# Second batch's normalised activations: transposed through an on-chip staging tile into a DRAM scratch, reloaded by chunk parts at the batch turn, with a single projection staging tile and a new unit order

A Trainium2 kernel in raw Bass, reviewed for correctness before it was run.

## The reference

~~~python
import numpy as np
import jax
import jax.numpy as jnp
def _softmax(x, axis=-1):
    return jax.nn.softmax(x, axis=axis)
def _gelu(x):
    return jax.nn.gelu(x, approximate=True)
def _silu(x):
    return jax.nn.silu(x)
def _sigmoid(x):
    return jax.nn.sigmoid(x)
def _layernorm(x, axis=-1, eps=1e-05):
    m = jnp.mean(x, axis=axis, keepdims=True)
    v = jnp.var(x, axis=axis, keepdims=True)
    return (x - m) / jnp.sqrt(v + eps)
def _scatter_add(tgt, idx, src, axis=0):
    return tgt.at[idx].add(src)
def _segment_sum(src, seg, n):
    return jax.ops.segment_sum(src, seg, n)
kernel_name = 'mk_sandwich_d1_jaxref_r2_2c6d74'
def setup_inputs(seed: int=0):
    np.random.seed(seed)
    _w = jnp.asarray
    def _L0_attn_setup():
        import jax, jax.numpy as jnp
        import numpy as np
        NUM_HEADS = 16
        key = jax.random.key(seed)
        ks = jax.random.split(key, 9)
        B, S, D = (2, 1024, 1024)
        scale = 1.0 / np.sqrt(D).astype(np.float32)
        x = jax.random.normal(ks[0], (B, S, D), jnp.float32)
        wq = jax.random.normal(ks[1], (D, D), jnp.float32) * scale
        wk = jax.random.normal(ks[2], (D, D), jnp.float32) * scale
        wv = jax.random.normal(ks[3], (D, D), jnp.float32) * scale
        wo = jax.random.normal(ks[4], (D, D), jnp.float32) * scale
        bq = jax.random.normal(ks[5], (D,), jnp.float32) * 0.02
        bk = jax.random.normal(ks[6], (D,), jnp.float32) * 0.02
        bv = jax.random.normal(ks[7], (D,), jnp.float32) * 0.02
        bo = jax.random.normal(ks[8], (D,), jnp.float32) * 0.02
        return {'x': x, 'wq': wq, 'bq': bq, 'wk': wk, 'bk': bk, 'wv': wv, 'bv': bv, 'wo': wo, 'bo': bo}
    _L0_attn_in = _L0_attn_setup()
    def _L0_ffn_setup():
        import jax, jax.numpy as jnp
        import numpy as np
        B, T, D = (4, 512, 1024)
        N, S, H = (8, 8, 8)
        ETA = 1.0
        key = jax.random.key(seed)
        ks = jax.random.split(key, 9)
        return {'x': jax.random.normal(ks[0], (B, T, D), jnp.float32), 'select_weight': jax.random.normal(ks[1], (N, D, S), jnp.float32) / D, 'select_mean_diff': jax.random.normal(ks[2], (N, D), jnp.float32) / D, 'imp_center': jax.random.normal(ks[3], (N,), jnp.float32), 'imp_slope': jax.random.normal(ks[4], (N,), jnp.float32) * 5.0, 'lora_update': jax.random.normal(ks[5], (N, D, H), jnp.float32) * 0.02, 'lora_degen': jax.random.normal(ks[6], (N, D, H), jnp.float32) * 0.02, 'bias_w': jax.random.normal(ks[7], (N, D), jnp.float32) * 0.02, 'debias_w': jax.random.normal(ks[8], (N, D), jnp.float32) * 0.02}
    _L0_ffn_in = _L0_ffn_setup()
    _d = {'L0_attn_x': _L0_attn_in['x'], 'L0_attn_wq': _L0_attn_in['wq'], 'L0_attn_bq': _L0_attn_in['bq'], 'L0_attn_wk': _L0_attn_in['wk'], 'L0_attn_bk': _L0_attn_in['bk'], 'L0_attn_wv': _L0_attn_in['wv'], 'L0_attn_bv': _L0_attn_in['bv'], 'L0_attn_wo': _L0_attn_in['wo'], 'L0_attn_bo': _L0_attn_in['bo'], 'L0_ffn_select_weight': _L0_ffn_in['select_weight'], 'L0_ffn_select_mean_diff': _L0_ffn_in['select_mean_diff'], 'L0_ffn_imp_center': _L0_ffn_in['imp_center'], 'L0_ffn_imp_slope': _L0_ffn_in['imp_slope'], 'L0_ffn_lora_update': _L0_ffn_in['lora_update'], 'L0_ffn_lora_degen': _L0_ffn_in['lora_degen'], 'L0_ffn_bias_w': _L0_ffn_in['bias_w'], 'L0_ffn_debias_w': _L0_ffn_in['debias_w']}
    _x0 = _d['L0_attn_x']
    _d['L0_attn_x'] = jax.random.normal(jax.random.fold_in(jax.random.key(seed), 1), (2, 2048, 1024), dtype=_x0.dtype)
    del _x0
    return _d
def reference(L0_attn_x, L0_attn_wq, L0_attn_bq, L0_attn_wk, L0_attn_bk, L0_attn_wv, L0_attn_bv, L0_attn_wo, L0_attn_bo, L0_ffn_select_weight, L0_ffn_select_mean_diff, L0_ffn_imp_center, L0_ffn_imp_slope, L0_ffn_lora_update, L0_ffn_lora_degen, L0_ffn_bias_w, L0_ffn_debias_w):
    def _L0_attn_ref(x, wq, bq, wk, bk, wv, bv, wo, bo):
        import jax, jax.numpy as jnp
        import numpy as np
        NUM_HEADS = 16
        B, S, D = x.shape
        H = NUM_HEADS
        hd = D // H
        inv_sqrt_hd = jnp.float32(1.0 / np.sqrt(hd))
        q = (x @ wq.T + bq).reshape(B, S, H, hd)
        k = (x @ wk.T + bk).reshape(B, S, H, hd)
        v = (x @ wv.T + bv).reshape(B, S, H, hd)
        scores = jnp.einsum('bqhd,bkhd->bhqk', q, k) * inv_sqrt_hd
        causal = jnp.triu(jnp.ones((S, S), dtype=bool), k=1)
        scores = jnp.where(causal[None, None, :, :], -jnp.inf, scores)
        probs = jax.nn.softmax(scores, axis=-1)
        attn = jnp.einsum('bhqk,bkhd->bqhd', probs, v).reshape(B, S, D)
        return attn @ wo.T + bo
    def _L0_ffn_ref(x, select_weight, select_mean_diff, imp_center, imp_slope, lora_update, lora_degen, bias_w, debias_w):
        import jax, jax.numpy as jnp
        import numpy as np
        B, T, D = (4, 512, 1024)
        N, S, H = (8, 8, 8)
        ETA = 1.0
        x_diff = x[:, None, :, :] - select_mean_diff[None, :, None, :]
        x_diff = x_diff / jnp.linalg.norm(x_diff, axis=3, keepdims=True)
        cont = jnp.einsum('nds,bntd->bnts', select_weight, x_diff) ** 2
        score = cont.sum(axis=-1)
        gate = jax.nn.sigmoid(imp_slope[None, :, None] * (score - imp_center[None, :, None]))
        sel_scale = gate.max(axis=1)[..., None]
        sel_idx = gate.argmax(axis=1)
        debias = jnp.take(debias_w, sel_idx, axis=0)
        bias = jnp.take(bias_w, sel_idx, axis=0)
        upd = jnp.take(lora_update, sel_idx, axis=0)
        dgn = jnp.take(lora_degen, sel_idx, axis=0)
        x_debias = x - debias
        mod_x = jnp.einsum('btdh,btd->bth', upd, x_debias)
        degen_up = jnp.einsum('btdh,bth->btd', dgn, mod_x)
        mod_x_bias = ETA * (bias + degen_up)
        return (1.0 - sel_scale) * x + sel_scale * mod_x_bias
    x = L0_attn_x
    x = x + _layernorm(_L0_attn_ref(_layernorm(x, axis=-1), L0_attn_wq, L0_attn_bq, L0_attn_wk, L0_attn_bk, L0_attn_wv, L0_attn_bv, L0_attn_wo, L0_attn_bo), axis=-1)
    x = x + _layernorm(_L0_ffn_ref(_layernorm(x, axis=-1), L0_ffn_select_weight, L0_ffn_select_mean_diff, L0_ffn_imp_center, L0_ffn_imp_slope, L0_ffn_lora_update, L0_ffn_lora_degen, L0_ffn_bias_w, L0_ffn_debias_w), axis=-1)
    return x
_drawn_inputs = setup_inputs
def setup_inputs(seed=0):
    import zlib
    import numpy as np
    out = dict(_drawn_inputs(seed))
    spreads = {}
    factors = {'L0_attn_bq': 4.513, 'L0_attn_bk': 8.0, 'L0_ffn_debias_w': 5.239}
    for name, (base, spread) in spreads.items():
        noise = np.random.default_rng([zlib.crc32(name.encode()), seed]).standard_normal(out[name].shape)
        drawn = base * np.exp(spread * noise) if base else spread * noise
        out[name] = jnp.asarray(drawn.astype(out[name].dtype))
    for name, factor in factors.items():
        out[name] = (out[name] * factor).astype(out[name].dtype)
    return out
~~~

## The kernel before

This version passed the check below.

Parts that the change does not touch are left out, as marked.

~~~python
import math
from contextlib import ExitStack
import concourse.bass as bass
from concourse import mybir
ALU = mybir.AluOpType
ACT = mybir.ActivationFunctionType
F32 = mybir.dt.float32
F16 = mybir.dt.float16
BF16 = mybir.dt.bfloat16
AX_X = mybir.AxisListType.X
P = 128
B, S, D, H = 2, 2048, 1024, 16
HD = D // H
BH = B * H
KT = D // P
EPS = 1e-5
QT = S // P
N_EXP, N_SEL, N_LOW = 8, 8, 8
FF = N_EXP * N_SEL + N_EXP * N_LOW + N_EXP
LOWS = N_EXP * N_LOW
BIAS_HI, BIAS_LO = LOWS, LOWS + 32
X_SCALE, W_SCALE, QKV_SCALE, P_SCALE = 2.0 ** 4, 2.0 ** 8, 2.0 ** 3, 2.0 ** 8
LOG_P_SCALE = math.log(P_SCALE)
PROJ_UNSCALE = QKV_SCALE / (X_SCALE * W_SCALE)
SOFTMAX_SCALE = HD ** -0.5 / QKV_SCALE ** 2
OUT_UNSCALE = 1.0 / (QKV_SCALE * W_SCALE)
FFN_SCALE = 2.0 ** 12
DOTS_UNSCALE = 1.0 / (X_SCALE * FFN_SCALE)
PAIRS = BH // 2
HALF_PAIRS = PAIRS // B
HEADS = (slice(0, HD), slice(HD, P))
W_COLS = KT * P + P
CHUNK = 8
STEPS = []
# ... lines 35 to 37 left out
NSTEP = len(STEPS)
PER_ROUND = 3
N_ROUND = NSTEP // PER_ROUND
NTASK = 2 * NSTEP
LAG = 3
S_RING, P_RING, HL_RING, PT_RING = 3, 3, 6, 4
N_UNIT = 12
UNITS = {"start": [(m, c) for c in range(4) for m in "kqv"],
         "mid": [("k", 0), ("k", 1), ("k", 2), ("k", 3), ("q", 3), ("q", 0), ("v", 0), ("v", 1), ("v", 2), ("v", 3),
                 ("q", 1), ("q", 2)],
         "turn": [("k", 0), ("q", 0), ("v", 0), ("k", 1), ("q", 1), ("v", 1), ("k", 3), ("q", 3), ("k", 2), ("v", 3),
                  ("v", 2), ("q", 2)],
         "last": []}
UNITS["pre"] = UNITS["turn"]
KIND = {PAIRS - 1: "last", HALF_PAIRS - 2: "pre", HALF_PAIRS - 1: "turn"}
order_of = lambda p: UNITS["start" if p == 0 else KIND.get(p - 1, "mid")]
WHICH = {"q": 0, "k": 1, "v": 2}
ATOMS = {"q": KT, "k": KT, "v": 4 * KT}
STEPS_PER_UNIT = NSTEP // N_UNIT
last_step = lambda kind, m: STEPS_PER_UNIT * (1 + max(u for u, (n, c) in enumerate(UNITS[kind]) if n == m)) - 1
SPLITS = {kind: {1: "q", last_step(kind, "k") + 1: "k", last_step(kind, "v") + 1: "v"} for kind in ("mid", "pre", "turn")}
SPLITS["last"] = {}
LN_TILES = S // P
FREE_STEPS = [(p, i) for p in range(PAIRS) for i in range(1, NSTEP, PER_ROUND)][1:]
NORM_STEPS = {tile: FREE_STEPS[3 * tile:3 * tile + 3] for tile in range(LN_TILES)}
def norm_tiles(p, i, part):
    return [tile for tile, at in NORM_STEPS.items() if at[part] == (p, i)]
TURN_CHUNKS = [0, 1, 3, 2]
TURN_TILES = [4 * c + i for c in TURN_CHUNKS for i in range(4)]
TURN_STEPS = {"pre": {8 + 2 * i: i for i in range(8)}, "turn": {2 * i: 8 + i for i in range(8)}}
START_AT = [4 * (u // 3) + 6 + u % 3 for u in range(N_UNIT)]
FIRST_LATE = min(u for u in range(N_UNIT) if START_AT[u] >= LN_TILES)
def units_ending(kind, i):
    return [i // STEPS_PER_UNIT] if UNITS[kind] and i >= 0 and i % STEPS_PER_UNIT == STEPS_PER_UNIT - 1 else []
def attend_phase(nc, x, w_pairs, unit_in, mask_in, xn_scratch, o_scratch, arena, fin):
    with ExitStack() as ctx:
        sb = lambda name, shape, dt: ctx.enter_context(nc.sbuf_tensor(name, shape, dt))
        psum = lambda name: ctx.enter_context(nc.psum_tensor(name, [P, 512], F32))
        sem = lambda name: ctx.enter_context(nc.semaphore(name))
        xt = arena[:].rearrange("p (l k n) -> p l k n", l=2, k=KT)
        w_raw = sb("w_raw", [P, W_COLS], F32)
        w = sb("w", [P, 3, 2, KT * P], F16)
        bias_cols = sb("bias_cols", [P, 2], F32)
        bv_row = sb("bv_row", [P, P], F32)
        full = [sb(f"full{i}", [P, 512], F32) for i in range(2)]
        nat = [sb(f"nat{i}", [P, 4, S], F16) for i in range(2)]
        v = [sb(f"v{i}", [P, QT, 2, 2, HD + 2], F16) for i in range(2)]
        probs = [sb(f"probs{i}", [P, CHUNK * P], F32) for i in range(P_RING)]
        hl = [sb(f"hl{i}", [P, 2 * CHUNK * P], F16) for i in range(HL_RING)]
        pt = [sb(f"pt{i}", [P, 2 * CHUNK, P], F16) for i in range(PT_RING)]
        neg_max = sb("neg_max", [P, N_ROUND, 3, 2], F32)
        exp_bias = sb("exp_bias", [P, N_ROUND, 3, 2], F32)
        bias_min = sb("bias_min", [P, 2], F32)
        factor = sb("factor", [P, 2, 2], F32)
        o_part = sb("o_part", [P, 2, 2, HD + 1], F32)
        o_long = sb("o_long", [P, 2, HD + 1], F32)
        inv_long = sb("inv_long", [P, 2], F32)
        inv_short = sb("inv_short", [P, 2], F32)
        o_rows = sb("o_rows", [P, 2, 4, 2, HD], F32)
        o_hl = sb("o_hl", [P, 2, 2, 4, 2 * HD], F16)
        unit_rows = sb("unit_rows", [P, 2, P], BF16)
        mask = sb("mask", [P, 2, P], BF16)
        x_in = sb("x_in", [P, D], F32)
        xn = sb("xn", [P, 2 * D], F16)
        stats = sb("stats_a", [P, 2, 6], F32)
        moments = sb("moments_a", [P, 2], F32)
        var_eps = sb("var_eps_a", [P, 1], F32)
        rstd = sb("rstd_a", [P, 1], F32)
        eps = sb("eps_a", [P, 1], F32)
        minus_half = sb("minus_half_a", [P, 1], F32)
        s_ps = [ctx.enter_context(nc.psum_tensor(f"s_ps{i}", [P, CHUNK * P], F32)) for i in range(S_RING)]
        o_ps, u_ps = psum("o_ps"), psum("u_ps")
        o_acc = o_ps[:, 0:6 * (HD + 1)].rearrange("p (a h f) -> p a h f", a=3, h=2)
        consts_loaded = sem("consts_loaded_a")
        set_done = sem("set_done_a")
        pool_set = sem("pool_set")
        zeros_set = sem("zeros_set")
        xn_stored = sem("xn_stored")
        x_loaded = [sem(f"x_loaded{i}") for i in range(P_RING + 1)]
        stats_done = sem("stats_done_a")
        moments_done = sem("moments_done_a")
        var_done = sem("var_done_a")
        rstd_done = sem("rstd_done_a")
        x_norm_done = sem("x_norm_done")
        xn_hi_done = sem("xn_hi_done")
        xn_lo_done = sem("xn_lo_done")
        xt_done = [sem(f"xt_done{i}") for i in range(4)]
        w_loaded = sem("w_loaded")
        w_hi_done = sem("w_hi_done")
        w_lo_done = sem("w_lo_done")
        unit_done = sem("unit_done")
        full_done = sem("full_done")
        unit_hi_done = sem("unit_hi_done")
        unit_lo_done = sem("unit_lo_done")
        s_done = sem("s_done")
        max_done = sem("max_done")
# ... lines 134 to 173 left out
        def next_split(p, kind, i):
            m = SPLITS[kind].get(i)
            target = p + 1 if m == "q" else p + 2
            return (target, m) if m and target < PAIRS else None
        def units_before(p, needed):
            return N_UNIT * p + max(u for u, unit in enumerate(order_of(p)) if unit in needed) + 1
        def bank_of(p, u):
            return s_ps[S_RING - 1][:, 0:512] if p == 0 and u % 2 else u_ps[:]
        def dst_of(p, m, c, part):
            if m == "v":
                return v[p % 2][:, 4 * c:4 * c + 4, part, :, 0:HD]
            return nat[p % 2][:, 2 * WHICH[m] + part, c * 512:(c + 1) * 512]
        def shaped(m, tile):
            return tile[:].rearrange("p (t h f) -> p t h f", t=4, h=2) if m == "v" else tile[:]
        block = ctx.enter_context(nc.Block())
        @block.sync
        def _(sp):
            def load_x(tile, sem_, b, t):
                sp.dma_start(tile[:], x_view[b, t]).then_inc(sem_, 16)
            def transpose_x(n, i, source):
                tok = i * P
                sp.dma_start_transpose(xt.rearrange("p l k n -> p (l k) n")[:, :, tok:tok + P], source).then_inc(
                    xt_done[n % 4], 16)
            def load_weight(p, m):
                if weight_at(p, m) > 1:
                    sp.wait_ge(w_lo_done, weight_at(p, m) - 1)
                sp.dma_start(w_raw[:], w_pairs[p % HALF_PAIRS, WHICH[m]]).then_inc(w_loaded, 16)
            def transpose_probs(p, i):
                nb = STEPS[i][2]
                for h in range(2):
                    n = NTASK * p + 2 * i + h
                    if n >= PT_RING:
                        sp.wait_ge(pv_done, n - PT_RING + 1)
                    sp.wait_ge(p_lo_done, n + 1)
                    sp.dma_start_transpose(pt[n % PT_RING][:, 0:2 * nb, :], hl[n % HL_RING][:, 0:2 * nb * P]).then_inc(
                        pt_done[n % PT_RING], 16)
            def store_rows(p, half):
                cols = slice(p % HALF_PAIRS * P, (p % HALF_PAIRS + 1) * P)
                sp.wait_ge(o_lo_done, 2 * p + half + 1)
                for which in range(2):
                    first = min(STEPS[PER_ROUND * r + 2 * which][0] for r in range(4 * half, 4 * half + 4))
                    for part in range(2):
                        sp.dma_start(o_scratch[p // HALF_PAIRS, first:first + 4, :, part, cols].rearrange("t p c -> p t c"),
                                     o_hl[:, part, which]).then_inc(o_stored, 16)
            def body(p, kind):
                for i in range(NSTEP):
                    n = TURN_STEPS.get(kind, {}).get(i)
                    if n is not None:
                        tile = TURN_TILES[n]
                        sp.wait_ge(xn_stored, 16 * (tile + 1))
                        sp.wait_ge(unit_done, units_before(HALF_PAIRS - 1, [(m, tile // 4) for m in "qkv"]))
                        transpose_x(LN_TILES + n, tile, xn_scratch[tile])
                    for tile in norm_tiles(p, i - 1, 2):
                        sp.wait_ge(xn_lo_done, LN_TILES + tile + 1)
                        sp.dma_start(xn_scratch[tile], xn[:]).then_inc(xn_stored, 16)
                        if tile + 1 < LN_TILES:
                            load_x(x_in, x_loaded[P_RING], 1, tile + 1)
                    if p == 0 and i == 0:
                        load_x(x_in, x_loaded[P_RING], 1, 0)
                    step = step_of(p, i, kind)
                    if step:
                        transpose_probs(*step)
                    split = next_split(p, kind, i - 1)
                    if split:
# ... lines 238 to 245 left out
                    if kind == "last" and i == 0:
                        sp.wait_ge(unit_done, N_UNIT * PAIRS)
                        sp.wait_ge(s_done, NTASK * (PAIRS - 1))
                        sp.wait_ge(mix_set, 2)
                        for k in range(4):
                            sp.dma_start(wo_raw[k], fin["w_view"][k]).then_inc(wo_loaded[k], 16)
                        for tile, source in fin["loads"]:
                            sp.dma_start(tile, source).then_inc(fin_loaded, 16)
                    if kind == "last" and i >= 4 and i < KT:
                        sp.wait_ge(wo_lo_done, i - 3)
                        sp.dma_start(wo_raw[i % 4], fin["w_view"][i]).then_inc(wo_loaded[i % 4], 16)
                if kind == "last":
                    store_rows(p, 1)
            for i in range(P_RING):
                load_x(probs[i], x_loaded[i], 0, i)
            load_weight(0, "k")
            sp.dma_start(fin["ident"][:], fin["ident_in"]).then_inc(consts_loaded, 16)
            sp.dma_start(unit_rows[:], unit_in).then_inc(consts_loaded, 16)
            sp.dma_start(mask[:], mask_in).then_inc(consts_loaded, 16)
            for i in range(LN_TILES):
                sp.wait_ge(xn_lo_done, i + 1)
                transpose_x(i, i, hl[i % 4][:])
                if i + P_RING < LN_TILES:
                    load_x(probs[i % P_RING], x_loaded[i % P_RING], 0, i + P_RING)
                if i < 2:
                    load_weight(0, "vq"[i])
                if i == 3:
                    load_weight(1, "k")
            load_weight(1, "v")
            load_weight(1, "q")
            for i in range(LAG):
# ... lines 277 to 280 left out
        def _(pe):
            def scores(p, i):
                t, k0, nb, acc = STEPS[i]
                n = NTASK * p + 2 * i
                pe.wait_ge(unit_lo_done, units_before(p, [("q", t // 4)] + [("k", c) for c in range((k0 + nb + 3) // 4)]))
                if n >= S_RING - 1:
                    pe.wait_ge(exp_done, n + 2 - S_RING)
                rows, qk = slice(t * P, (t + 1) * P), nat[p % 2]
                q_hi, q_lo, k_hi, k_lo = range(4)
                for at in range(0, nb * P, 512):
                    end = min(nb * P, at + 512)
                    keys = slice(k0 * P + at, k0 * P + end)
                    diagonal = end == nb * P and k0 + nb == t + 1
                    for q, k in ((q_lo, k_hi), (q_hi, k_lo), (q_hi, k_hi)):
# ... lines 295 to 298 left out
                    if diagonal:
                        for part in range(2):
                            for h in range(2):
                                mm = nc.tensor.matmul(s_ps[(n + h) % S_RING][:, end - P:end], unit_rows[HEADS[h], part, :],
                                                      mask[HEADS[h], part, :], start=False, stop=(part == 1))
                mm.then_inc(s_done, 2)
            def times_v(p, i, h):
# ... lines 306 to 308 left out
                if h == 0:
                    pe.wait_ge(unit_lo_done, units_before(p, [("v", c) for c in range((k0 + nb + 3) // 4)]))
                pe.wait_ge(pt_done[n % PT_RING], 16 * (n // PT_RING + 1))
                if first and done >= 1:
# ... lines 313 to 322 left out
            def project(p, u, a0, a1):
                m, c = order_of(p)[u]
                bank = bank_of(p, u)
                hi, lo = (w[:, WHICH[m], part, :].rearrange("p (k n) -> p k n", k=KT) for part in range(2))
                if a0 == 0:
                    pe.wait_ge(w_lo_done, weight_at(p, m))
                    if p in (0, HALF_PAIRS):
                        tiles = 4 * (c + 1) if p == 0 else LN_TILES + 4 * (TURN_CHUNKS.index(c) + 1)
                        for i in range(4):
                            pe.wait_ge(xt_done[i], 4 * tiles)
                    free = N_UNIT * p + u if p >= 1 else u - 1
                    if free >= 1:
                        pe.wait_ge(full_done, free)
                for a in range(a0, a1):
# ... lines 337 to 348 left out
                    if last:
                        mm.then_inc(unit_done, 1)
            def body(p, kind):
                for i in range(NSTEP):
# ... lines 353 to 361 left out
            pe.wait_ge(consts_loaded, 48)
            for u in range(N_UNIT):
                project(0, u, 0, ATOMS[order_of(0)[u][0]])
            pe.wait_ge(set_done, 2)
            pe.wait_ge(full_done, N_UNIT)
            for i in range(LAG):
                scores(0, i)
            pairs(body)
        @block.vector
        def _(dve):
# ... lines 372 to 399 left out
                    nc.vector.tensor_scalar(bias_cols[:, WHICH[m]:WHICH[m] + 1], w_raw[:, KT * P:KT * P + 1], QKV_SCALE,
                                            None, ALU.mult)
                nc.vector.scalar_tensor_tensor(w[:, WHICH[m], 1, :], w_raw[:, 0:KT * P], W_SCALE, w[:, WHICH[m], 0, :],
                                               ALU.mult, ALU.subtract).then_inc(w_lo_done, 1)
            def unit_full(p, u):
                m, c = order_of(p)[u]
                bank = bank_of(p, u)
                dve.wait_ge(unit_done, N_UNIT * p + u + 1)
                dve.wait_ge(w_lo_done, weight_at(p, m))
                if N_UNIT * p + u >= 2:
                    dve.wait_ge(unit_lo_done, N_UNIT * p + u - 1)
                if m == "v":
                    nc.vector.scalar_tensor_tensor(full[u % 2][:].rearrange("p (t f) -> p t f", t=4),
                                                   bank.rearrange("p (t f) -> p t f", t=4), PROJ_UNSCALE,
                                                   bv_row[:].unsqueeze(1).broadcast_to([P, 4, P]), ALU.mult,
                                                   ALU.add).then_inc(full_done, 1)
                else:
                    nc.vector.tensor_scalar(full[u % 2][:], bank, PROJ_UNSCALE,
                                            bias_cols[:, WHICH[m]:WHICH[m] + 1], ALU.mult, ALU.add).then_inc(full_done, 1)
            def row_max(p, i):
                r, (t, k0, nb, acc) = i // PER_ROUND, STEPS[i]
                for h in range(2):
                    n = NTASK * p + 2 * i + h
                    dve.wait_ge(s_done, NTASK * p + 2 * i + 2)
                    nc.vector.tensor_reduce(neg_max[:, r, acc, h:h + 1], s_ps[n % S_RING][:, 0:nb * P], AX_X, ALU.max,
                                            negate=True).then_inc(max_done, 1)
                    dve.wait_ge(max_done, n + 1)
# ... lines 427 to 495 left out
            def body(p, kind):
                for i in range(NSTEP):
# ... lines 498 to 515 left out
                    for tile in norm_tiles(p, i, 1):
                        norm_apply(LN_TILES + tile, x_in)
                    for tile in norm_tiles(p, i, 2):
                        xn_low(LN_TILES + tile, x_in, xn)
                    if kind == "last":
                        if i == 0:
                            dve.wait_ge(unit_done, N_UNIT * PAIRS)
                            nc.vector.memset(fin["mix_w2"][:], 0.0).then_inc(mix_set, 1)
                            nc.vector.memset(fin["bias"][:], 0.0).then_inc(mix_set, 1)
# ... lines 525 to 537 left out
            norm_stats(0, probs[0], x_loaded[0], 0)
            for i in range(LN_TILES):
                norm_apply(i, probs[i % P_RING])
                if i + 1 < LN_TILES:
                    norm_stats(i + 1, probs[(i + 1) % P_RING], x_loaded[(i + 1) % P_RING], (i + 1) // P_RING)
                xn_low(i, probs[i % P_RING], hl[i % 4])
                if i < 3:
                    split_weight(0, "kvq"[i])
                for u in range(FIRST_LATE):
                    if i == START_AT[u]:
                        unit_full(0, u)
            for u in range(FIRST_LATE, N_UNIT):
                unit_full(0, u)
            split_weight(1, "k")
# ... lines 552 to 557 left out
        def _(act):
            def xn_high(i, tile, out):
                act.wait_ge(x_norm_done, i + 1)
                nc.scalar.activation(out[:, 0:D], tile[:], ACT.Copy, scale=X_SCALE).then_inc(xn_hi_done, 1)
            def split_weight(p, m):
                act.wait_ge(w_loaded, 16 * weight_at(p, m))
                if p >= 1:
                    act.wait_ge(unit_done, units_before(p - 1, [(m, c) for c in range(4)]))
                nc.scalar.activation(w[:, WHICH[m], 0, :], w_raw[:, 0:KT * P], ACT.Copy, scale=W_SCALE).then_inc(
                    w_hi_done, 1)
            def unit_high(p, u):
                m, c = order_of(p)[u]
                act.wait_ge(full_done, N_UNIT * p + u + 1)
                if m == "v" and p >= 2:
                    act.wait_ge(pv_done, NTASK * (p - 1))
                if m != "v" and p >= 2:
                    act.wait_ge(s_done, NTASK * (p - 1))
                nc.scalar.activation(dst_of(p, m, c, 0), shaped(m, full[u % 2]), ACT.Copy).then_inc(unit_hi_done, 1)
            def exponentials(p, i, h):
                r, (t, k0, nb, acc) = i // PER_ROUND, STEPS[i]
                n = NTASK * p + 2 * i + h
                act.wait_ge(bias_done, n + 1)
                if n >= P_RING:
                    act.wait_ge(p_lo_done, n - P_RING + 1)
                nc.scalar.activation(probs[n % P_RING][:, 0:nb * P], s_ps[n % S_RING][:, 0:nb * P], ACT.Exp,
                                     bias=exp_bias[:, r, acc, h:h + 1], scale=SOFTMAX_SCALE).then_inc(exp_done, 1)
                act.wait_ge(exp_done, n + 1)
                if n >= HL_RING:
                    old = n - HL_RING
                    act.wait_ge(pt_done[old % PT_RING], 16 * (old // PT_RING + 1))
                nc.scalar.activation(hl[n % HL_RING][:, 0:nb * P], probs[n % P_RING][:, 0:nb * P], ACT.Copy).then_inc(
                    p_hi_done, 1)
            def chunk_factors(p, r):
# ... lines 591 to 598 left out
            def rows_high(n):
# ... lines 600 to 603 left out
                nc.scalar.activation(o_hl[:, 0].rearrange("p w t c -> p (w t c)"),
                                     o_rows[:].rearrange("p w t h f -> p (w t h f)"), ACT.Copy).then_inc(o_hi_done, 1)
            def wo_high(k):
                act.wait_ge(wo_centered, k + 1)
                nc.scalar.activation(fin["w_hi"][:, k, :], wo_raw[k % 4], ACT.Copy).then_inc(wo_hi_done, 1)
            def body(p, kind):
                for i in range(NSTEP):
# ... lines 611 to 622 left out
                        split_weight(*split)
                    if i % PER_ROUND == 1:
                        chunk_factors(p, i // PER_ROUND)
                    if i == 13 or i == 1 and p > 0:
                        rows_high(2 * p + (0 if i == 13 else -1))
                    if kind == "last" and 2 <= i < 2 + KT:
                        wo_high(i - 2)
                    for tile in norm_tiles(p, i, 1):
                        if tile > 0:
                            act.wait_ge(xn_stored, 16 * tile)
                        xn_high(LN_TILES + tile, x_in, xn)
                if kind == "last":
                    rows_high(2 * p + 1)
            for i in range(LN_TILES):
                if i >= 4:
                    act.wait_ge(xt_done[i % 4], 16 * (i // 4))
                xn_high(i, probs[i % P_RING], hl[i % 4])
                if i < 3:
                    split_weight(0, "kvq"[i])
                for u in range(FIRST_LATE):
                    if i == START_AT[u]:
                        unit_high(0, u)
            for u in range(FIRST_LATE, N_UNIT):
                unit_high(0, u)
            split_weight(1, "k")
            for i in range(4):
                act.wait_ge(xt_done[i], 64)
            act.wait_ge(xn_lo_done, LN_TILES)
            for i in range(LAG):
                for h in range(2):
# ... lines 653 to 655 left out
            pairs(body)
        @block.gpsimd
        def _(pool):
            nc.gpsimd.memset(eps[:], EPS).then_inc(pool_set, 1)
            nc.gpsimd.memset(minus_half[:], -0.5).then_inc(pool_set, 1)
            pool.wait_ge(pool_set, 2)
            def norm_scale(i):
                pool.wait_ge(moments_done, i + 1)
                nc.gpsimd.tensor_tensor(var_eps[:], moments[:, 1:2], eps[:], ALU.add).then_inc(var_done, 1)
                pool.wait_ge(var_done, i + 1)
                nc.gpsimd.tensor_tensor(rstd[:], var_eps[:], minus_half[:], ALU.pow).then_inc(rstd_done, 1)
            def probs_low(p, i, h):
                n, w = NTASK * p + 2 * i + h, STEPS[i][2] * P
                pool.wait_ge(p_hi_done, n + 1)
                hi = hl[n % HL_RING][:, 0:w]
                nc.gpsimd.tensor_tensor(hl[n % HL_RING][:, w:2 * w], probs[n % P_RING][:, 0:w], hi,
                                        ALU.subtract).then_inc(p_lo_done, 1)
            def unit_low(p, u):
                m, c = order_of(p)[u]
                pool.wait_ge(unit_hi_done, N_UNIT * p + u + 1)
                nc.gpsimd.tensor_tensor(dst_of(p, m, c, 1), shaped(m, full[u % 2]), dst_of(p, m, c, 0),
                                        ALU.subtract).then_inc(unit_lo_done, 1)
            def long_rows(p, r):
                n = N_ROUND * p + r
                pool.wait_ge(inv_long_done, n + 1)
                if n >= 4:
                    pool.wait_ge(o_lo_done, n // 4)
                nc.gpsimd.tensor_tensor(o_rows[:, 0, STEPS[PER_ROUND * r][0] % 4], o_long[:, :, 0:HD],
                                        inv_long[:].unsqueeze(2).broadcast_to([P, 2, HD]), ALU.mult).then_inc(
                    long_done, 1)
            def rows_low(n):
                pool.wait_ge(o_hi_done, n + 1)
                hi, lo = (o_hl[:, part].rearrange("p w t c -> p (w t c)") for part in range(2))
                nc.gpsimd.tensor_tensor(lo, o_rows[:].rearrange("p w t h f -> p (w t h f)"), hi, ALU.subtract).then_inc(
                    o_lo_done, 1)
            def body(p, kind):
                for i in range(NSTEP):
# ... lines 693 to 704 left out
                    if i == 13 or i == 1 and p > 0:
                        rows_low(2 * p + (0 if i == 13 else -1))
                    for tile in norm_tiles(p, i, 0):
                        norm_scale(LN_TILES + tile)
                if kind == "last":
                    long_rows(p, N_ROUND - 1)
                    rows_low(2 * p + 1)
            for i in range(LN_TILES):
                norm_scale(i)
                for u in range(FIRST_LATE):
                    if i == START_AT[u]:
                        unit_low(0, u)
            for u in range(FIRST_LATE, N_UNIT):
                unit_low(0, u)
            for i in range(LAG):
# ... lines 720 to 722 left out
def finish_inputs(nc, ctx, x, o_scratch, wo, b_o, ident_in, ffn_in, ffn_probe, ffn_mix, own_in, rank_in, center, slope):
    arena = ctx.enter_context(nc.sbuf_tensor("arena", [P, 2 * KT * S], F16))
    taken = [0]
    def place(cols, dt, rows=P):
# ... lines 727 to 729 left out
        assert taken[0] <= 2 * KT * S
        view = arena[0:rows, at:at + n]
        return view.bitcast(F32) if dt == F32 else view
    by_block = lambda ap: ap.rearrange("p (k n) -> p k n", k=KT)
    fin = dict(
        arena=arena,
        ident=ctx.enter_context(nc.sbuf_tensor("ident_bc", [P, P], F32)),
# ... lines 737 to 766 left out
def finish_phase(nc, fin, out):
    with ExitStack() as ctx:
        sb = lambda name, shape, dt: ctx.enter_context(nc.sbuf_tensor(name, shape, dt))
        psum = lambda name, shape: ctx.enter_context(nc.psum_tensor(name, shape, F32))
        sem = lambda name: ctx.enter_context(nc.semaphore(name))
        ring = lambda n, name, shape, dt: [sb(f"{name}{i}", shape, dt) for i in range(n)]
        NT = B * QT
        HALF = 512
        halves = [slice(0, HALF), slice(HALF, D)]
        SEL, LOW, DIF = slice(0, 64), slice(64, 128), slice(128, 136)
        DIST_SCALE = X_SCALE ** 2 / D
# ... lines 778 to 961 left out
        def _(dve):
# ... lines 963 to 991 left out
            GATE_STEPS = 18
# ... lines 993 to 1092 left out
        def _(act):
# ... lines 1094 to 1107 left out
            def x2_high(m):
                act.wait_ge(x2_done, m + 1)
                if m >= 2:
                    act.wait_ge(x2t_loaded[m % 2], 16 * (m // 2))
                nc.scalar.activation(x2_hl[m % 2][:, 0:D], x2[m % X2][:], ACT.Copy).then_inc(x2_hi_done, 1)
            def gate_exp(m):
                act.wait_ge(logit_done, m + 1)
                nc.scalar.activation(select[:, 6, :], select[:, 5, :], ACT.Exp, scale=-1.0).then_inc(gate_exp_done, 1)
            def mix_transposed(m):
                act.wait_ge(mix_ps_done, m + 1)
                if m >= 1:
                    act.wait_ge(ffn_done, 2 * m)
                nc.scalar.activation(mix_t[:], mix_ps[:], ACT.Copy).then_inc(mix_t_done, 1)
            def ffn_gated(m):
                for h in range(2):
# ... lines 1123 to 1147 left out
            steps(step)
        @block.gpsimd
        def _(pool):
            nc.gpsimd.memset(minus_half[:], -0.5).then_inc(set_done, 1)
            pool.wait_ge(set_done, 1)
            def zero_mean_rstd(m, total, var, rstd, total_done, var_done, rstd_done, read):
                pool.wait_ge(total_done, m + 1)
                if m >= SC:
                    pool.wait_ge(read, m - SC + 1)
                nc.gpsimd.tensor_scalar(var[m % SC][:], total[m % SC][:], 1.0 / D, EPS, ALU.mult, ALU.add).then_inc(
                    var_done, 1)
                pool.wait_ge(var_done, m + 1)
                nc.gpsimd.tensor_tensor(rstd[m % SC][:], var[m % SC][:], minus_half[:], ALU.pow).then_inc(rstd_done, 1)
            def x2_scale(m):
                at = m % SC
                pool.wait_ge(moments_done, m + 1)
                if m >= SC:
                    pool.wait_ge(x2_done, m - SC + 1)
                    pool.wait_ge(dots_read, m - SC + 1)
                nc.gpsimd.tensor_scalar(neg_mean[at][:], moments[at][:, 0:1], -1.0, None, ALU.mult)
                nc.gpsimd.tensor_scalar(x1_var[at][:], moments[at][:, 1:2], EPS, X_SCALE ** -2, ALU.add, ALU.mult).then_inc(
                    x1_var_done, 1)
                pool.wait_ge(x1_var_done, m + 1)
                nc.gpsimd.tensor_tensor(x1_rstd[at][:], x1_var[at][:], minus_half[:], ALU.pow).then_inc(x1_rstd_done, 1)
                pool.wait_ge(x1_rstd_done, m + 1)
                nc.gpsimd.tensor_tensor(shift[at][:], neg_mean[at][:], x1_rstd[at][:], ALU.mult).then_inc(shift_done, 1)
                nc.gpsimd.tensor_tensor(part2[at][:], moments[at][:, 1:2], x1_rstd[at][:], ALU.mult).then_inc(part2_done, 1)
                pool.wait_ge(part2_done, m + 1)
                nc.gpsimd.tensor_tensor(norm2[at][:], part2[at][:], x1_rstd[at][:], ALU.mult).then_inc(norm2_done, 1)
            def x2_low(m):
                pool.wait_ge(x2_hi_done, m + 1)
                if m >= 2:
                    pool.wait_ge(x2t_loaded[m % 2], 16 * (m // 2))
                nc.gpsimd.tensor_tensor(x2_hl[m % 2][:, D:2 * D], x2[m % X2][:], x2_hl[m % 2][:, 0:D],
                                        ALU.subtract).then_inc(x2_lo_done, 1)
            def step(m, has):
                if has(-1):
                    zero_mean_rstd(m - 1, attn_sum, attn_var, attn_rstd, attn_sum_done, attn_var_done, attn_rstd_done,
                                   x1_done)
                if has(-4):
                    zero_mean_rstd(m - 4, y_sum, y_var, y_rstd, y_sum_done, y_var_done, y_rstd_done, result_done)
                if has(-1):
                    x2_scale(m - 1)
                    x2_low(m - 1)
            steps(step)
def attention_ffn(nc, x, w_pairs, w_o, b_o, ffn_in, ffn_probe, ffn_mix, center, slope, ident, unit_rows, mask, own,
                  rank, out):
    xn_scratch = nc.dram_tensor("xn_scratch", (S // P, P, 2 * D), F16, kind="Internal").ap()
    o_scratch = nc.dram_tensor("o_scratch", (B, QT, P, 2, D), F16, kind="Internal").ap()
    with ExitStack() as ctx:
        fin = finish_inputs(nc, ctx, x, o_scratch, w_o, b_o, ident, ffn_in, ffn_probe, ffn_mix, own, rank, center, slope)
        attend_phase(nc, x, w_pairs, unit_rows, mask, xn_scratch, o_scratch, fin["arena"], fin)
        finish_phase(nc, fin, out)
def kernel(L0_attn_x, L0_attn_wq, L0_attn_bq, L0_attn_wk, L0_attn_bk, L0_attn_wv, L0_attn_bv, L0_attn_wo, L0_attn_bo,
           L0_ffn_select_weight, L0_ffn_select_mean_diff, L0_ffn_imp_center, L0_ffn_imp_slope, L0_ffn_lora_update,
           L0_ffn_lora_degen, L0_ffn_bias_w, L0_ffn_debias_w):
    import ml_dtypes
    import numpy as np
    import concourse.bacc as bacc
    from concourse.bass_utils import run_bass_kernel_spmd
    a = np.asarray
    by_column = lambda w: a(w).transpose(1, 0, 2).reshape(D, -1)
    hp = HALF_PAIRS
    w_in = np.stack([a(w).T.reshape(KT, P, hp, P).transpose(2, 1, 0, 3).reshape(hp, P, KT * P)
                     for w in (L0_attn_wq, L0_attn_wk, L0_attn_wv)], axis=1)
    bias = np.zeros((hp, 3, P, P), np.float32)
    bias[:, 0, :, 0], bias[:, 1, :, 0] = a(L0_attn_bq).reshape(hp, P), a(L0_attn_bk).reshape(hp, P)
    bias[:, 2] = np.broadcast_to(a(L0_attn_bv).reshape(hp, 1, P), (hp, P, P))
    w_pairs = np.concatenate([w_in, bias], axis=3)
    expert = np.concatenate([np.repeat(np.arange(N_EXP), N_SEL), N_EXP + np.repeat(np.arange(N_EXP), N_LOW),
                             np.arange(N_EXP)])
    by_half = lambda m: np.tile(m.reshape(2, HD, P).transpose(1, 0, 2), (2, 1, 1)).astype(ml_dtypes.bfloat16)
    arrays = {
        "x": a(L0_attn_x).reshape(B * S, D),
        "w_pairs": w_pairs,
        "w_o": a(L0_attn_wo).T,
        "b_o": a(L0_attn_bo),
# ... lines 1225 to 1230 left out
        "ident": np.eye(P, dtype=np.float32),
        "unit_rows": by_half(np.eye(P)),
        "mask": by_half(np.where(np.arange(P)[None, :] > np.arange(P)[:, None], -1e30, 0.0)),
        "own": (np.arange(2 * N_EXP)[:, None] == expert[None, :]).astype(np.float32),
        "rank": np.broadcast_to(np.arange(N_EXP, 0, -1, dtype=np.float32), (P, N_EXP)),
# ... lines 1236 to 1238 left out
    for name, array in arrays.items():
        array = np.ascontiguousarray(array)
        given[f"in_{name}"] = array
        aps.append(nc.dram_tensor(f"in_{name}", array.shape, mybir.dt.from_np(array.dtype), kind="ExternalInput").ap())
    aps.append(nc.dram_tensor("out", (B * S, D), F32, kind="ExternalOutput").ap())
# ... lines 1244 to 1247 left out
~~~

## The change

The kernel normalises the second batch's 16 token tiles in the background while the first batch's head pairs run. This version transposes each tile as soon as it is ready, into `xn_t`, and stores the transposed form in `xt_scratch`, so the batch turn needs only plain loads of 512-token chunks in four parts each instead of sixteen DMA transposes. The turn's projection order becomes chunk by chunk, `k`, `v`, `q`, so each chunk of `xt` is freed and refilled as a whole. To make room for `xn_t`, `full` shrinks from two tiles to one, and its writer waits for the previous unit's low half.

~~~diff
--- before.py
+++ after.py
@@ -44,10 +44,9 @@
 N_UNIT = 12
 UNITS = {"start": [(m, c) for c in range(4) for m in "kqv"],
          "mid": [("k", 0), ("k", 1), ("k", 2), ("k", 3), ("q", 3), ("q", 0), ("v", 0), ("v", 1), ("v", 2), ("v", 3),
                  ("q", 1), ("q", 2)],
-         "turn": [("k", 0), ("q", 0), ("v", 0), ("k", 1), ("q", 1), ("v", 1), ("k", 3), ("q", 3), ("k", 2), ("v", 3),
-                  ("v", 2), ("q", 2)],
+         "turn": [(m, c) for c in (0, 1, 3, 2) for m in "kvq"],
          "last": []}
 UNITS["pre"] = UNITS["turn"]
 KIND = {PAIRS - 1: "last", HALF_PAIRS - 2: "pre", HALF_PAIRS - 1: "turn"}
 order_of = lambda p: UNITS["start" if p == 0 else KIND.get(p - 1, "mid")]
@@ -62,15 +61,15 @@
 NORM_STEPS = {tile: FREE_STEPS[3 * tile:3 * tile + 3] for tile in range(LN_TILES)}
 def norm_tiles(p, i, part):
     return [tile for tile, at in NORM_STEPS.items() if at[part] == (p, i)]
 TURN_CHUNKS = [0, 1, 3, 2]
-TURN_TILES = [4 * c + i for c in TURN_CHUNKS for i in range(4)]
-TURN_STEPS = {"pre": {8 + 2 * i: i for i in range(8)}, "turn": {2 * i: 8 + i for i in range(8)}}
+TURN_PARTS = [(c, j) for c in TURN_CHUNKS for j in range(4)]
+TURN_STEPS = {"pre": {7 + 2 * i: i for i in range(8)}, "turn": {2 * i: 8 + i for i in range(8)}}
 START_AT = [4 * (u // 3) + 6 + u % 3 for u in range(N_UNIT)]
 FIRST_LATE = min(u for u in range(N_UNIT) if START_AT[u] >= LN_TILES)
 def units_ending(kind, i):
     return [i // STEPS_PER_UNIT] if UNITS[kind] and i >= 0 and i % STEPS_PER_UNIT == STEPS_PER_UNIT - 1 else []
-def attend_phase(nc, x, w_pairs, unit_in, mask_in, xn_scratch, o_scratch, arena, fin):
+def attend_phase(nc, x, w_pairs, unit_in, mask_in, xt_scratch, o_scratch, arena, fin):
     with ExitStack() as ctx:
         sb = lambda name, shape, dt: ctx.enter_context(nc.sbuf_tensor(name, shape, dt))
         psum = lambda name: ctx.enter_context(nc.psum_tensor(name, [P, 512], F32))
         sem = lambda name: ctx.enter_context(nc.semaphore(name))
@@ -78,9 +77,9 @@
         w_raw = sb("w_raw", [P, W_COLS], F32)
         w = sb("w", [P, 3, 2, KT * P], F16)
         bias_cols = sb("bias_cols", [P, 2], F32)
         bv_row = sb("bv_row", [P, P], F32)
-        full = [sb(f"full{i}", [P, 512], F32) for i in range(2)]
+        full = sb("full", [P, 512], F32)
         nat = [sb(f"nat{i}", [P, 4, S], F16) for i in range(2)]
         v = [sb(f"v{i}", [P, QT, 2, 2, HD + 2], F16) for i in range(2)]
         probs = [sb(f"probs{i}", [P, CHUNK * P], F32) for i in range(P_RING)]
         hl = [sb(f"hl{i}", [P, 2 * CHUNK * P], F16) for i in range(HL_RING)]
@@ -98,8 +97,9 @@
         unit_rows = sb("unit_rows", [P, 2, P], BF16)
         mask = sb("mask", [P, 2, P], BF16)
         x_in = sb("x_in", [P, D], F32)
         xn = sb("xn", [P, 2 * D], F16)
+        xn_t = sb("xn_t", [P, 2 * KT, P], F16)
         stats = sb("stats_a", [P, 2, 6], F32)
         moments = sb("moments_a", [P, 2], F32)
         var_eps = sb("var_eps_a", [P, 1], F32)
         rstd = sb("rstd_a", [P, 1], F32)
@@ -111,9 +111,10 @@
         consts_loaded = sem("consts_loaded_a")
         set_done = sem("set_done_a")
         pool_set = sem("pool_set")
         zeros_set = sem("zeros_set")
-        xn_stored = sem("xn_stored")
+        xn_turned = sem("xn_turned")
+        xt_stored = sem("xt_stored")
         x_loaded = [sem(f"x_loaded{i}") for i in range(P_RING + 1)]
         stats_done = sem("stats_done_a")
         moments_done = sem("moments_done_a")
         var_done = sem("var_done_a")
@@ -189,12 +190,19 @@
         @block.sync
         def _(sp):
             def load_x(tile, sem_, b, t):
                 sp.dma_start(tile[:], x_view[b, t]).then_inc(sem_, 16)
-            def transpose_x(n, i, source):
+            def transpose_x(i, source):
                 tok = i * P
                 sp.dma_start_transpose(xt.rearrange("p l k n -> p (l k) n")[:, :, tok:tok + P], source).then_inc(
-                    xt_done[n % 4], 16)
+                    xt_done[i % 4], 16)
+            def load_chunk(n):
+                c, j = TURN_PARTS[n]
+                blocks = slice(4 * j, 4 * j + 4)
+                sp.wait_ge(xt_stored, 16 * 4 * (c + 1))
+                sp.wait_ge(unit_done, units_before(HALF_PAIRS - 1, [(m, c) for m in "qkv"]))
+                sp.dma_start(xt.rearrange("p l k n -> p (l k) n")[:, blocks, c * 512:(c + 1) * 512],
+                             xt_scratch[c, :, blocks]).then_inc(xt_done[n % 4], 16)
             def load_weight(p, m):
                 if weight_at(p, m) > 1:
                     sp.wait_ge(w_lo_done, weight_at(p, m) - 1)
                 sp.dma_start(w_raw[:], w_pairs[p % HALF_PAIRS, WHICH[m]]).then_inc(w_loaded, 16)
@@ -218,15 +226,18 @@
             def body(p, kind):
                 for i in range(NSTEP):
                     n = TURN_STEPS.get(kind, {}).get(i)
                     if n is not None:
-                        tile = TURN_TILES[n]
-                        sp.wait_ge(xn_stored, 16 * (tile + 1))
-                        sp.wait_ge(unit_done, units_before(HALF_PAIRS - 1, [(m, tile // 4) for m in "qkv"]))
-                        transpose_x(LN_TILES + n, tile, xn_scratch[tile])
+                        load_chunk(n)
+                    for tile in norm_tiles(p, i - 4, 2):
+                        c, toks = tile // 4, slice(tile % 4 * P, (tile % 4 + 1) * P)
+                        sp.wait_ge(xn_turned, 16 * (tile + 1))
+                        sp.dma_start(xt_scratch[c, :, :, toks], xn_t[:]).then_inc(xt_stored, 16)
                     for tile in norm_tiles(p, i - 1, 2):
                         sp.wait_ge(xn_lo_done, LN_TILES + tile + 1)
-                        sp.dma_start(xn_scratch[tile], xn[:]).then_inc(xn_stored, 16)
+                        if tile >= 1:
+                            sp.wait_ge(xt_stored, 16 * tile)
+                        sp.dma_start_transpose(xn_t[:], xn[:]).then_inc(xn_turned, 16)
                         if tile + 1 < LN_TILES:
                             load_x(x_in, x_loaded[P_RING], 1, tile + 1)
                     if p == 0 and i == 0:
                         load_x(x_in, x_loaded[P_RING], 1, 0)
@@ -263,9 +274,9 @@
             sp.dma_start(unit_rows[:], unit_in).then_inc(consts_loaded, 16)
             sp.dma_start(mask[:], mask_in).then_inc(consts_loaded, 16)
             for i in range(LN_TILES):
                 sp.wait_ge(xn_lo_done, i + 1)
-                transpose_x(i, i, hl[i % 4][:])
+                transpose_x(i, hl[i % 4][:])
                 if i + P_RING < LN_TILES:
                     load_x(probs[i % P_RING], x_loaded[i % P_RING], 0, i + P_RING)
                 if i < 2:
                     load_weight(0, "vq"[i])
@@ -405,17 +416,17 @@
                 m, c = order_of(p)[u]
                 bank = bank_of(p, u)
                 dve.wait_ge(unit_done, N_UNIT * p + u + 1)
                 dve.wait_ge(w_lo_done, weight_at(p, m))
-                if N_UNIT * p + u >= 2:
-                    dve.wait_ge(unit_lo_done, N_UNIT * p + u - 1)
+                if N_UNIT * p + u >= 1:
+                    dve.wait_ge(unit_lo_done, N_UNIT * p + u)
                 if m == "v":
-                    nc.vector.scalar_tensor_tensor(full[u % 2][:].rearrange("p (t f) -> p t f", t=4),
+                    nc.vector.scalar_tensor_tensor(full[:].rearrange("p (t f) -> p t f", t=4),
                                                    bank.rearrange("p (t f) -> p t f", t=4), PROJ_UNSCALE,
                                                    bv_row[:].unsqueeze(1).broadcast_to([P, 4, P]), ALU.mult,
                                                    ALU.add).then_inc(full_done, 1)
                 else:
-                    nc.vector.tensor_scalar(full[u % 2][:], bank, PROJ_UNSCALE,
+                    nc.vector.tensor_scalar(full[:], bank, PROJ_UNSCALE,
                                             bias_cols[:, WHICH[m]:WHICH[m] + 1], ALU.mult, ALU.add).then_inc(full_done, 1)
             def row_max(p, i):
                 r, (t, k0, nb, acc) = i // PER_ROUND, STEPS[i]
                 for h in range(2):
@@ -571,9 +582,9 @@
                 if m == "v" and p >= 2:
                     act.wait_ge(pv_done, NTASK * (p - 1))
                 if m != "v" and p >= 2:
                     act.wait_ge(s_done, NTASK * (p - 1))
-                nc.scalar.activation(dst_of(p, m, c, 0), shaped(m, full[u % 2]), ACT.Copy).then_inc(unit_hi_done, 1)
+                nc.scalar.activation(dst_of(p, m, c, 0), shaped(m, full), ACT.Copy).then_inc(unit_hi_done, 1)
             def exponentials(p, i, h):
                 r, (t, k0, nb, acc) = i // PER_ROUND, STEPS[i]
                 n = NTASK * p + 2 * i + h
                 act.wait_ge(bias_done, n + 1)
@@ -628,9 +639,9 @@
                     if kind == "last" and 2 <= i < 2 + KT:
                         wo_high(i - 2)
                     for tile in norm_tiles(p, i, 1):
                         if tile > 0:
-                            act.wait_ge(xn_stored, 16 * tile)
+                            act.wait_ge(xn_turned, 16 * tile)
                         xn_high(LN_TILES + tile, x_in, xn)
                 if kind == "last":
                     rows_high(2 * p + 1)
             for i in range(LN_TILES):
@@ -672,9 +683,9 @@
                                         ALU.subtract).then_inc(p_lo_done, 1)
             def unit_low(p, u):
                 m, c = order_of(p)[u]
                 pool.wait_ge(unit_hi_done, N_UNIT * p + u + 1)
-                nc.gpsimd.tensor_tensor(dst_of(p, m, c, 1), shaped(m, full[u % 2]), dst_of(p, m, c, 0),
+                nc.gpsimd.tensor_tensor(dst_of(p, m, c, 1), shaped(m, full), dst_of(p, m, c, 0),
                                         ALU.subtract).then_inc(unit_lo_done, 1)
             def long_rows(p, r):
                 n = N_ROUND * p + r
                 pool.wait_ge(inv_long_done, n + 1)
@@ -1191,13 +1202,13 @@
                     x2_low(m - 1)
             steps(step)
 def attention_ffn(nc, x, w_pairs, w_o, b_o, ffn_in, ffn_probe, ffn_mix, center, slope, ident, unit_rows, mask, own,
                   rank, out):
-    xn_scratch = nc.dram_tensor("xn_scratch", (S // P, P, 2 * D), F16, kind="Internal").ap()
+    xt_scratch = nc.dram_tensor("xt_scratch", (4, P, 2 * KT, 512), F16, kind="Internal").ap()
     o_scratch = nc.dram_tensor("o_scratch", (B, QT, P, 2, D), F16, kind="Internal").ap()
     with ExitStack() as ctx:
         fin = finish_inputs(nc, ctx, x, o_scratch, w_o, b_o, ident, ffn_in, ffn_probe, ffn_mix, own, rank, center, slope)
-        attend_phase(nc, x, w_pairs, unit_rows, mask, xn_scratch, o_scratch, fin["arena"], fin)
+        attend_phase(nc, x, w_pairs, unit_rows, mask, xt_scratch, o_scratch, fin["arena"], fin)
         finish_phase(nc, fin, out)
 def kernel(L0_attn_x, L0_attn_wq, L0_attn_bq, L0_attn_wk, L0_attn_bk, L0_attn_wv, L0_attn_bv, L0_attn_wo, L0_attn_bo,
            L0_ffn_select_weight, L0_ffn_select_mean_diff, L0_ffn_imp_center, L0_ffn_imp_slope, L0_ffn_lora_update,
            L0_ffn_lora_degen, L0_ffn_bias_w, L0_ffn_debias_w):
~~~

## The check

The check is the build for the chip, then a run in the instruction-level simulator with its race detector on. The run must end, and the outputs must be finite and agree with the reference within bounds. The ways it can end:

A. it passes
B. a data race: two accesses to the same memory (SBUF, PSUM or DRAM) that nothing orders, a PSUM bank conflict among them
C. a semaphore race: a wait that different increments can meet, or an increment or clear that is not ordered with a wait and can change what the wait sees
D. deadlock or hang: instructions wait on each other for ever, whether the build finds the cycle, the simulator stops, or the run times out
E. NaN or inf turns up in an output or on the way
F. wrong values: finite, but they differ from the reference by more than the check allows
G. a read of memory that was never written or still holds another tile's data, or an access out of bounds
H. the build refuses the kernel: no space, an operand or instruction that the hardware rules do not allow, or a check of the builder such as low-precision accumulation
I. the chip stops the program with an error

## The review, before the run

**Step count.** `CHUNK = 8` and `QT = 16` give eight query tiles one step and eight tiles two, so `NSTEP` is 24. `store_rows` agrees: its rounds `4 * half` to `4 * half + 3` make `N_ROUND` 8. `STEPS_PER_UNIT` is 2.

**Least trusted: the delayed store of `xn_t`.**
- The transpose is issued under `norm_tiles(p, i - 1, 2)` and the store under `norm_tiles(p, i - 4, 2)`, both inside `for i in range(NSTEP)`. `norm_tiles` compares with the exact pair `(p, i)`, so a delay never carries into the next pair.
- `FREE_STEPS` has i in 1, 4, ..., 22, eight per pair, with the first dropped. Part 2 of a tile is flat index 3·tile + 3.
- Tiles 0 to 5 therefore finish at (0,10), (0,19), (1,4), (1,13), (1,22) and (2,7).
- With delay 1 the latest issue is step 23, which exists. With delay 4, a tile finishing at 19 stores at 23, but one finishing at 22 needs step 26, which does not exist. In pair 2 the argument is negative for i < 4 and matches nothing.
- Tile 4 at (1,22) is thus transposed at (1,23) and never stored. Tile 12, at (4,22), has the same fault.

**Counts on `xt_stored`.**
- Tiles 0 to 3 store at (0,14), (0,23), (1,8) and (1,17), bringing the semaphore to 64.
- Tile 4's transpose waits `sp.wait_ge(xt_stored, 16 * tile)` = 64 and passes.
- Tile 5's transpose, at pair 2 step 8, waits for 80. The only missing increment is tile 4's store, which is nowhere in the program.
- The sync engine also issues `transpose_probs`, so no further `pt_done` arrives. PE stops in `times_v`, and the other engines stop behind it.

**Checked and safe.**
- `xn`: ACT rewrites it after `act.wait_ge(xn_turned, 16 * tile)`. With one transpose in flight, the count is unambiguous.
- `xn_t`: the store waits `xn_turned` at 16·(tile+1). The next transpose waits for the earlier stores. This is ordered for every tile that gets a store.
- `xt_scratch`: `[P, 16, 128]` into `[c, :, :, toks]` matches in shape. Readers wait for 64·(c+1), which is the right count if all stores existed.
- `xt` reuse: chunk 0's units of pair 7 end at pair-6 step 5 and its load starts at 7. Chunk 1 ends at 11 and loads from 15. Chunks 3 and 2 load in the "turn" pair, after all of pair 6's units.
- `xt_done`: four parts per chunk, one per semaphore. `4 * tiles` = 80, 96, 112, 128 agrees with four earlier increments of 16 plus one per chunk. Parts n and n+4 share one semaphore, as the old transposes did. That code is not reached before pair 6.
- `full`: `dve.wait_ge(unit_lo_done, N_UNIT * p + u)` requires all earlier low halves, and each follows its high half. The startup chain through ACT and GpSimd is linear, with no cycle.
- `SPLITS` for "turn" become q at 1, k at 20 and v at 22, each after that matrix's last unit (steps 19 and 21 for k and v).
- SBUF: +4096 for `xn_t`, −2048 for `full`. The visible tensors come to about 212,300 bytes per partition, against about 208 KiB usable by the Trainium skill's page on SBUF. This is tight, but `full` seems to have been cut for that reason.
- The transpose `[P, 16, P]` from `[P, 2048]` has the form already used for `pt` and `hl`, and every transpose stays on the sync queue.
- Numerics: same values and split; only the place of the transpose moves.

The build could still refuse on space in the parts not shown. Nothing earlier than pair 2 step 8 looks like a race.

Chances: A 2%, B 2%, C 1%, D 90%, E 0%, F 1%, G 1%, H 3%, I 0%.

Forecast: D.

## The result

The version deadlocked.

~~~text
DeadlockException: Deadlock detected!
simulate(): machine quiescent with 49 timeline(s) still parked — deadlock:
  core 0 I-33862: parked on SemWait { wait: SyncWait { sync_type: semaphore, id: 109, ant_name: Some("x_loaded3"), wait_mode: sem_ge_imm, wait_value: Some(112), wait_reg: None }, receive_overhead_ns: 7 }
  core 0 I-33863: parked on DeviceAcquire { device: Engine { engine: DVE, component: WAIT_STAGE }, role: OTHER, parts: DeviceParts { mask: 65535, mode: 0 } }
  core 0 I-33866: parked on DeviceAcquire { device: Engine { engine: DVE, component: WAIT_STAGE }, role: OTHER, parts: DeviceParts { mask: 65535, mode: 0 } }
  core 0 I-40135: parked on SemWait { wait: SyncWait { sync_type: semaphore, id: 130, ant_name: Some("bias_done"), wait_mode: sem_ge_imm, wait_value: Some(125), wait_reg: None }, receive_overhead_ns: 4 }
  core 0 I-45631: parked on SemWait { wait: SyncWait { sync_type: semaphore, id: 111, ant_name: Some("moments_done_a"), wait_mode: sem_ge_imm, wait_value: Some(23), wait_reg: None }, receive_overhead_ns: 35 }
  core 0 I-45633: parked on DeviceAcquire { device: Engine { engine: Pool, component: WAIT_STAGE }, role: OTHER, parts: DeviceParts { mask: 65535, mode: 0 } }
  core 0 I-45635: parked on DeviceAcquire { device: Engine { engine: Pool, component: WAIT_STAGE }, role: OTHER, parts: DeviceParts { mask: 65535, mode: 0 } }
  core 0 I-45637: parked on DeviceAcquire { device: Engine { engine: Pool, component: WAIT_STAGE }, role: OTHER, parts: DeviceParts { mask: 65535, mode: 0 } }
  core 0 I-45639: parked on DeviceAcquire { device: Engine { engine: Pool, component: WAIT_STAGE }, role: OTHER, parts: DeviceParts { mask: 65535, mode: 0 } }
  core 0 I-45641: parked on DeviceAcquire { device: Engine { engine: Pool, component: WAIT_STAGE }, role: OTHER, parts: DeviceParts { mask: 65535, mode: 0 } }
  core 0 I-45643: parked on DeviceAcquire { device: Engine { engine: Pool, component: WAIT_STAGE }, role: OTHER, parts: DeviceParts { mask: 65535, mode: 0 } }
  core 0 I-45645: parked on DeviceAcquire { device: Engine { engine: Pool, component: WAIT_STAGE }, role: OTHER, parts: DeviceParts { mask: 65535, mode: 0 } }
  core 0 I-528: parked on SemWait { wait: SyncWait { sync_type: semaphore, id: 105, ant_name: Some("xt_stored"), wait_mode: sem_ge_imm, wait_value: Some(80), wait_reg: None }, receive_overhead_ns: 0 }
  core 0 I-7987: parked on DeviceAcquire { device: Engine { engine: PE, component: WAIT_STAGE }, role: OTHER, parts: DeviceParts { mask: 65535, mode: 0 } }
[cut]
~~~

## The repair

A later version passed the same check. Against the failing version:

~~~diff
--- before.py
+++ after.py
@@ -222,19 +222,19 @@
                     first = min(STEPS[PER_ROUND * r + 2 * which][0] for r in range(4 * half, 4 * half + 4))
                     for part in range(2):
                         sp.dma_start(o_scratch[p // HALF_PAIRS, first:first + 4, :, part, cols].rearrange("t p c -> p t c"),
                                      o_hl[:, part, which]).then_inc(o_stored, 16)
             def body(p, kind):
                 for i in range(NSTEP):
                     n = TURN_STEPS.get(kind, {}).get(i)
                     if n is not None:
                         load_chunk(n)
-                    for tile in norm_tiles(p, i - 4, 2):
+                    for tile in norm_tiles(*divmod(p * NSTEP + i - 4, NSTEP), 2):
                         c, toks = tile // 4, slice(tile % 4 * P, (tile % 4 + 1) * P)
                         sp.wait_ge(xn_turned, 16 * (tile + 1))
                         sp.dma_start(xt_scratch[c, :, :, toks], xn_t[:]).then_inc(xt_stored, 16)
                     for tile in norm_tiles(p, i - 1, 2):
                         sp.wait_ge(xn_lo_done, LN_TILES + tile + 1)
                         if tile >= 1:
                             sp.wait_ge(xt_stored, 16 * tile)
                         sp.dma_start_transpose(xn_t[:], xn[:]).then_inc(xn_turned, 16)
                         if tile + 1 < LN_TILES:
~~~

## Why

**The fault.** The sync engine's `body` is meant to issue two delayed actions per normalised tile of the second batch:
- the transpose into `xn_t`, under `for tile in norm_tiles(p, i - 1, 2):`
- the store of `xn_t`, under `for tile in norm_tiles(p, i - 4, 2):`

`norm_tiles` tests `at[part] == (p, i)` exactly. A shifted step therefore matches only inside the same pair; nothing carries it into the next one.

**The arithmetic.** With `CHUNK = 8` and 16 query tiles, `NSTEP` is 24. The free steps of a pair are 1, 4, ..., 22, eight per pair, and the very first is dropped. Part 2 of tile t is therefore entry 3t + 3 of the undropped list.
- Tiles 0 to 3 finish at (0,10), (0,19), (1,4) and (1,13). Their stores fall at (0,14), (0,23), (1,8) and (1,17).
- Tile 4 finishes at (1,22). Its transpose is issued at (1,23), but its store would need step 26 of pair 1. At (2,2) the call is `norm_tiles(2, -2, 2)`, which is empty.
- Tile 12 finishes at (4,22) and loses its store in the same way. No other tile finishes at step 22.

**How the message comes about.** Four stores bring `xt_stored` to 64. Tile 5 finishes at (2,7), so its transpose belongs to trip (2,8). In that trip the sync engine passes the store loop, which has nothing to issue. It then reaches `sp.wait_ge(xt_stored, 16 * tile)` with tile 5, which asks for 80. The log shows this wait: `xt_stored`, `wait_value: Some(80)`.

The missing 16 would have come from tile 4's store, which precedes this point in the intended order but was never emitted. The ten later stores that were emitted would also raise the count, but they stand behind this wait on the same engine, so nothing can meet it.

The other parked waits fit a stopped sync engine:
- `load_x(x_in, x_loaded[P_RING], 1, tile + 1)` follows tile 5's transpose in program order. Loads of tiles 0 to 5 had raised `x_loaded3` to at most 96, and DVE waits for 112, which is tile 6.
- Pool waits for `moments_done_a` at 23. This is `norm_scale(LN_TILES + 6)`, the next link after tile 6's statistics.
- `bias_done` at 125 is n = 124, or pair 2, step 14, head 0, in `exponentials`. Its producer is in lines not printed; a stopped DVE is the likely reason.

**The repair.** The one changed line is `for tile in norm_tiles(*divmod(p * NSTEP + i - 4, NSTEP), 2):`. It subtracts the delay from a step number that counts through all pairs. At (2,2) the number is 48 + 2 − 4 = 46, and `divmod(46, 24)` is (1,22), so tile 4 is stored there, six steps before tile 5's transpose asks for 80. Tile 12 is stored at (5,2). In pair 0 the first four steps give pair −1 and match nothing, as they should.

This cures the fault rather than silencing the check, because the missing data now reaches `xt_scratch`. All sixteen stores together give 256, the value that `load_chunk` needs for chunk 3 in `sp.wait_ge(xt_stored, 16 * 4 * (c + 1))`. With two stores lost the total could never pass 224, so that wait would also have failed.

The transpose line keeps its plain `i - 1` and is safe, since 22 + 1 is 23, still inside the pair. The new `full`, the unit order, `TURN_STEPS` and the chunk loads are untouched by the repair and passed with it.

**Not settled.** The log is cut, so most parked timelines are unseen. PE appears only behind its full wait stage, and the wait at its head is not shown.

## On a chip

A chip would very likely hang as well: the store that should raise `xt_stored` to 80 is absent from the program and every later store stands behind the wait, so the sync engine would wait for ever. This rests on the code and on the Trainium skill's page "Debugging Trainium Hangs", which lists unsatisfiable semaphore waits as a cause of hangs; no chip run is shown.

## The review in hindsight

The review was right, and for the right reason. The deciding step was to compute the finishing step of each tile and test it against the end of the pair: "one finishing at 22 needs step 26, which does not exist". From there it counted the increments to 64 and named the wait for 80 at pair 2 step 8, the value and semaphore that the log prints. It also found tile 12, which the run never reached.

One real flaw concerns the aftermath: "PE stops in `times_v`, and the other engines stop behind it." This follows only `transpose_probs`. The line `load_x(x_in, x_loaded[P_RING], 1, tile + 1)` stands directly after the stuck transpose in the same loop, so DVE also loses tile 6's load. The log shows DVE parked on `x_loaded3` at 112, with no need of PE, and Pool on tile 6's moments. The printed code would have shown this second path.

## What to carry to other kernels

When an action is delayed by a number of steps inside a nested loop, list the latest step at which its trigger can fall and add the delay. If the sum passes the last step of the inner loop, the delay is subtracted from the inner index alone and the lookup compares exact (outer, inner) pairs, the action is dropped without an error when the program is generated. Count the increments actually emitted against each wait on that semaphore, leaving out those that stand behind the wait themselves. Lengthening a delay that was safe at one step needs the same check again; subtracting from a step number that runs through all outer trips avoids the boundary between trips, but not the end of the last trip.
